# A change to a kernel

A Trainium2 kernel in raw Bass. Each change is traced through the code before it is run; then its result is given, and at the end why.

## The inputs

From the reference program:

~~~python
kernel_name = 'mk_gnn_preln_d1_gnn_r8_615f7c'
~~~

The reference program's inputs, by name, type and shape:

~~~text
x: float32 [1250, 768]
src: int32 [20000]
dst: int32 [20000]
edge_type_34: int32 [20000]
L0_gnn_W_rel: float32 [34, 768, 768]
L0_gnn_W_root: float32 [768, 768]
L0_gnn_b_rgcn: float32 [768]
L0_gnn_W_gcn: float32 [768, 768]
L0_gnn_b_gcn: float32 [768]
~~~

## The kernel

This version passes the check below. Parts that the changes do not touch are left out, as marked.

~~~python
import concourse.bass as bass
from concourse import mybir
from contextlib import ExitStack
def relational_gnn_kernel(
    nc: bass.Bass,
    x: bass.AP,
    src: bass.AP,
    dst: bass.AP,
    edge_type: bass.AP,
    W_rel: bass.AP,
    W_root: bass.AP,
    b_rgcn: bass.AP,
    W_gcn: bass.AP,
    b_gcn: bass.AP,
    out: bass.AP,
):
    f32, f32r, f16, i32 = mybir.dt.float32, mybir.dt.float32r, mybir.dt.float16, mybir.dt.int32
    ALU = mybir.AluOpType
    ACT = mybir.ActivationFunctionType
    AX = mybir.AxisListType
    P = 128
    N, D = x.shape
    E = src.shape[0]
    R = W_rel.shape[0]
    ND, NB = 125, 10
    EP, ET = 125, 160
    assert ND * NB == N and EP * ET == E
    RECIPROCAL = (1 << 20) // ND + 1
    assert N * RECIPROCAL < 1 << 24 and all(n * RECIPROCAL >> 20 == n // ND for n in range(N))
    KC = D // P
    HALF = D // 2
    BANK = 512
    G = R + NB
    MSG_TILES = (E + R * P) // P
    U = 6
    AGG_TILES = -(-((E + NB * (P - 1)) // P) // U) * U
    TW = 192
    assert MSG_TILES % 2 == 0 and max(MSG_TILES, AGG_TILES) < TW
    assert MSG_TILES * P + ET < 1 << 15
    LAYERS = R + 2
    WN = KC * D
    EPS = 1e-5
    EARLY = 2
    COLS = ET // (NB - EARLY)
    assert COLS * (NB - EARLY) == ET
    SURE_PAIRS = ET // 2
    assert 2 * SURE_PAIRS <= MSG_TILES and ET % 2 == 0 and (MSG_TILES - 2 * SURE_PAIRS) % NB == 0
    AGG_GROUPS = AGG_TILES // U
    SURE_GROUPS = -(-E // (U * P))
    LAYER, BLK, TOTAL, END = range(4)
    h_dram = nc.dram_tensor("h_rows", (N, D), f32, kind="Internal").ap()
    msg_dram = nc.dram_tensor("message_rows", (MSG_TILES * P, D), f32, kind="Internal").ap()
    inv_dram = nc.dram_tensor("inverse_counts", (N * R, 1), f32, kind="Internal").ap()
    xw_dram = nc.dram_tensor("xw_rows", (N, D), f32, kind="Internal").ap()
    def nodes(ap):
        return ap.rearrange("(b d) f -> d b f", b=NB)
    def weights(ap):
        return ap.rearrange("(c p) n -> p c n", c=KC)
    with ExitStack() as ctx:
        def sb(name, shape, dt):
            return ctx.enter_context(nc.sbuf_tensor(name, shape, dt))
        def sem(name):
            return ctx.enter_context(nc.semaphore(name))
        ring_at = -(-nc.sbuf_base // 32) * 32
        sb("ring_memory", [P, 5 * WN], f32)
        free_at = [ring_at + 8 * WN]
        def placed(name, shape, dt, size):
            here = free_at[0]
            free_at[0] += -(-size // 32) * 32
            assert free_at[0] <= ring_at + 16 * WN
            return nc.alloc_sbuf_tensor_at(name, shape, dt, offset=here)
        wr = nc.alloc_sbuf_tensor_at("w_ring", [P, 2, 2, KC, D], f32r, offset=ring_at)
        wraw = nc.alloc_sbuf_tensor_at("w_raw", [P, KC, D], f32, offset=ring_at + 16 * WN)
        rows6 = wraw
        xt = sb("x_nodes", [ND, NB, D], f32)
        acc = sb("acc", [ND, NB, D], f32)
        rows = [sb(f"h_gathered{u}", [P, D], f32) for u in range(2)]
        ahi = [sb(f"a_hi{u}", [P, KC, P], f32r) for u in range(2)]
        alo = [sb(f"a_lo{u}", [P, KC, P], f32r) for u in range(2)]
        ysb = [sb(f"y_out{u}", [P, D], f32) for u in range(2)]
        idx_src = sb("idx_src", [P, TW], i32)
        idx_cell = sb("idx_cell", [P, TW], i32)
        idx_msg = sb("idx_msg", [P, TW], i32)
        idx_xw = sb("idx_xw", [P, TW], i32)
        dloc = sb("dst_local", [P, TW], f32)
        ctrl = sb("ctrl", [1, 4, TW], i32)
        dinv = sb("dinv", [ND, NB], f32)
        degree = sb("degree_kept", [ND, NB], f32)
        ident = sb("identity", [P, P], f32)
        iota_i = sb("iota_i", [P, R * NB], i32)
        iota_f = sb("iota_f", [P, TW], f32)
        iota_h = sb("iota_h", [P, R * NB], f16)
        part_i = sb("part_i", [P, 1], i32)
        part_f = sb("part_f", [P, 1], f32)
        idxbuf = [sb(f"idxbuf{u}", [P, 1], i32) for u in range(U)]
        cellbuf = [sb(f"cellbuf{u}", [P, 1], i32) for u in range(2)]
        invbuf = [sb(f"invbuf{u}", [P, 1], f32) for u in range(2)]
        selector = [sb(f"selector{u}", [P, P], f32) for u in range(3)]
        psT = [ctx.enter_context(nc.psum_tensor(f"psT{u}", [P, 2 * BANK], f32)) for u in range(2)]
        psY = [ctx.enter_context(nc.psum_tensor(f"psY{u}", [P, 2 * BANK], f32)) for u in range(2)]
        def tview(u, m):
            return psT[u][:, 0:D].rearrange("p (c m) -> p c m", c=KC)[:, :, 0:m]
        def product_view(bank, m):
            return bank[0:m, :].rearrange("p (h n) -> p h n", h=2)[:, :, 0:HALF]
        def yview(u, m):
            return product_view(psY[u], m)
        def agg_psum(n):
            bank = (psY[0], psY[1], psT[0])[n]
            return bank[0:ND, :].rearrange("p (h n) -> p h n", h=2)[:, :, 0:HALF]
        def halves(ap):
            return ap.rearrange("p (h n) -> p h n", h=2)
        s_edges, s_x, s_bias = sem("edges_loaded"), sem("x_loaded"), sem("bias_loaded")
        s_iota = sem("iota_made")
        s_dve = sem("vector_step")
        s_zero, s_fill = sem("zero_rows_made"), sem("zero_rows_stored")
        s_stats, s_std, s_norm = sem("stats_ready"), sem("std_ready"), sem("norm_ready")
        s_h, s_hst = sem("h_ready"), sem("h_stored")
        s_pos, s_sums, s_ctrl = sem("places_ready"), sem("small_products_copied"), sem("control_table_ready")
        s_dp1, s_dist, s_hotd = sem("dst_numbers_ready"), sem("distances_ready"), sem("dst_in_block_onehots_ready")
        s_wload, s_whi, s_wlo = sem("w_loaded"), sem("w_hi_ready"), sem("w_lo_ready")
        s_dT, s_dhi, s_dlo = sem("dense_transposed"), sem("dense_hi"), sem("dense_lo")
        s_dprod, s_dev = sem("dense_product"), sem("dense_evacuated")
        s_sm_in, s_sm = sem("small_operand"), sem("small_product")
        s_hot, s_tab = sem("onehots_ready"), sem("onehots_used")
        s_hot2, s_tab2 = sem("dst_onehots_ready"), sem("dst_onehots_used")
        s_tables2 = sem("dst_tables_ready")
        s_inv, s_invst = sem("inverse_ready"), sem("inverse_stored")
        s_deg, s_sdeg = sem("degree_ready"), sem("sqrt_degree_ready")
        s_tables = sem("tables_ready")
        s_rowi, s_celli = sem("row_index_copied"), sem("cell_index_copied")
        s_xb, s_rb = sem("x_plus_bias"), sem("root_plus_bias")
        s_rows = [sem(f"rows_gathered{u}") for u in range(2)]
        s_invg = [sem(f"inverse_gathered{u}") for u in range(2)]
        s_T, s_hi, s_lo = sem("tile_transposed"), sem("tile_hi"), sem("tile_lo")
        s_prod, s_evac = sem("tile_product"), sem("tile_evacuated")
        s_yst = [sem(f"messages_stored{u}") for u in range(2)]
        s_g6 = [[sem(f"agg{ph}_gathered{u}") for u in range(U)] for ph in range(2)]
        s_ai = [sem(f"agg{ph}_index") for ph in range(2)]
        s_sel = [sem(f"agg{ph}_selector") for ph in range(2)]
        s_ap = [sem(f"agg{ph}_product") for ph in range(2)]
        s_aa = [sem(f"agg{ph}_added") for ph in range(2)]
        s_passed = sem("waits_passed")
        s_xw, s_xwst = sem("xw_ready"), sem("xw_stored")
        s_fin, s_out = sem("out_ready"), sem("out_stored")
        s_self = sem("start_sums_ready")
        prep = ctx.enter_context(ExitStack())
        def tmp(name, shape, dt):
            return prep.enter_context(nc.sbuf_tensor(name, shape, dt))
        edges_i = placed("edges_i", [EP, 3, ET], i32, 12 * ET)
        src_f, dst_f, rel_f, blk_f, dp1_f, cell_f = (
            placed(name, [EP, ET], f32, 4 * ET) for name in ("src_f", "dst_f", "rel_f", "blk_f", "dp1_f", "cell_f"))
        scan_at = free_at[0]
        scan = placed("group_scan", [EP, G * ET], mybir.dt.int16, 2 * G * ET)
        hot = placed("group_onehot", [EP, G, ET], mybir.dt.int16, 2 * G * ET)
        pos_at = free_at[0]
        pos_f = placed("pos_f", [EP, 2, ET], f32, 8 * ET)
        pos_i = placed("pos_i", [EP, 2, ET], i32, 8 * ET)
        DEEP = COLS // 2
        distance = rows[1][0:EP, :].bitcast(f16)[:, 0:DEEP * P].rearrange("p (k n) -> p k n", k=DEEP)
        lo_i = pos_f[:, :, :].bitcast(i32)
        lo_f = tmp("lo_f", [EP, 2, ET], f32)
        hi_f = tmp("hi_f", [EP, 2, ET], f32)
        edge_v = tmp("edge_values", [EP, 3, ET], f32)
        tot = tmp("totals", [EP, G], f32)
        tots = tmp("totals_scan", [EP, G], f32)
        delta = tmp("delta", [EP, G], f32)
        savec = tmp("first_column", [EP, G], f32)
        tri = tmp("tri", [P, P], f32)
        ones = tmp("ones", [P, P], f32)
        c128 = tmp("c128", [P, P], f32)
        mcol = tmp("mask_columns", [P, 8], f32)
        masks = tmp("masks", [G, 3, P], f32)
        ncol = tmp("group_sizes", [G, 4], f32)
        ncol_i = tmp("group_sizes_i", [G, 2], i32)
        sums = tmp("small_products", [1, 2, TW + 2 + NB], f32)
        upto = tmp("blocks_up_to", [G, NB], f32)
        tri_t = tmp("tri_tiles", [G, G], f32)
        cmpt = tmp("starts_compared", [G, 2, TW], f32)
        rel_t = tmp("rel_of_tile", [P, TW], f32)
        stats = tmp("bn_stats", [ND, 2, 6], f32)
        mv = tmp("mean_var", [ND, NB, 2], f32)
        nrm = tmp("norm", [ND, 3, NB], f32)
        brow, bgcn = ysb[0][0:ND, :], ysb[1][0:ND, :]
        free_at[0] = scan_at
        oh_d = placed("dst_onehots", [EP, 2, DEEP, P], f16, 4 * DEEP * P)
        oh_lo1 = [placed(f"oh_lo1{u}", [EP, P], f32, 4 * P) for u in range(DEEP)]
        oh_m1 = [placed(f"oh_m1{u}", [EP, MSG_TILES], f32, 4 * MSG_TILES) for u in range(DEEP)]
        oh_c = [placed(f"oh_c{u}", [EP, NB * R], f16, 2 * NB * R) for u in range(DEEP)]
        assert free_at[0] <= pos_at
        oh_lo2 = [tmp(f"oh_lo2{u}", [EP, P], f16) for u in range(2)]
        oh_m2 = [tmp(f"oh_m2{u}", [EP, 3, AGG_TILES], f16) for u in range(2)]
        word = tmp("table_words", [P, 5, TW], i32)
        cnt = tmp("cell_counts", [ND, NB, R], f32)
        inv = tmp("inverse", [ND, NB, R], f32)
        deg = tmp("degree", [ND, 3, NB], f32)
        block = ctx.enter_context(nc.Block())
        def first_pair(j):
            return isinstance(j, int) and j == 0
        def every_pair(eng, pair, between=None):
            pair(0)
            with eng.Fori(1, SURE_PAIRS) as j:
                pair(j)
            if between:
                between()
            total = tiles_done(eng)
            with eng.Fori(SURE_PAIRS, MSG_TILES // 2) as j:
                with eng.If(2 * j < total):
                    pair(j)
        def layer_of(eng, t):
            word = eng.value_load(ctrl[0:1, LAYER, bass.ds(t, 1)], min_val=0, max_val=4 * R - 1)
            return word // 4, (word // 2) % 2, word % 2
        def tiles_done(eng):
            return eng.value_load(ctrl[0:1, TOTAL, 0:1], min_val=2 * SURE_PAIRS, max_val=MSG_TILES)
        def later_groups(eng, group):
            with eng.Fori(1, SURE_GROUPS) as j:
                group(j)
            total = dst_tiles_done(eng)
            with eng.Fori(SURE_GROUPS, AGG_GROUPS) as j:
                with eng.If(U * j < total):
                    group(j)
        def dst_tiles_done(eng):
            return eng.value_load(ctrl[0:1, TOTAL, 1:2], min_val=U * SURE_GROUPS, max_val=AGG_TILES)
        def tiles_to_end(eng, b):
            if b == NB - 1:
                return dst_tiles_done(eng)
            return eng.value_load(ctrl[0:1, END, b:b + 1], min_val=1, max_val=AGG_TILES)
        @block.sync
        def _(sp):
            for n, a in enumerate((src, dst, edge_type)):
                sp.dma_start(edges_i[:, n, :], a.rearrange("(p t) -> p t", p=EP)).then_inc(s_edges, 16)
            sp.dma_start(xt[:, :, :], nodes(x)).then_inc(s_x, 16)
            sp.dma_start(wraw[:, :, :], weights(W_root)).then_inc(s_wload, 16)
            sp.dma_start(brow, b_rgcn.partition_broadcast(ND)).then_inc(s_bias, 16)
            sp.dma_start(bgcn, b_gcn.partition_broadcast(ND)).then_inc(s_bias, 16)
            def load_relation(r):
                sp.wait_ge(s_wlo, 2 * r + 2)
                sp.wait_ge(s_whi, 2 * r + 2)
                sp.dma_start(wraw[:, :, :],
                             W_rel[bass.ds(r, 1), :, :].rearrange("o (c p) n -> p (o c) n", c=KC)
                             ).then_inc(s_wload, 16)
            sp.wait_ge(s_hst, 16 * EARLY)
            load_relation(0)
            sp.wait_ge(s_zero, 1)
            part = (MSG_TILES - 2 * SURE_PAIRS) // NB * P
            spare = part * D // (P * P)
            for b in range(NB):
                sp.wait_ge(s_hst, 16 * (b + 1))
                at = 2 * SURE_PAIRS * P + b * part
                sp.dma_start(msg_dram[at:at + part, :].rearrange("r (k d) -> (r k) d", d=P)
                             .rearrange("(n p) d -> p n d", p=P),
                             selector[0][:, :].unsqueeze(1).broadcast_to((P, spare, P))).then_inc(s_fill, 16)
            with sp.Fori(1, R) as r:
                load_relation(r)
            sp.wait_ge(s_wlo, 2 * R + 2)
            sp.wait_ge(s_whi, 2 * R + 2)
            sp.dma_start(wraw[:, :, :], weights(W_gcn)).then_inc(s_wload, 16)
            for b in range(NB):
                sp.wait_ge(s_xw, b + 1)
                sp.dma_start(xw_dram[b * ND:(b + 1) * ND, :], acc[:, b, :]).then_inc(s_xwst, 16)
            for b in range(NB):
                sp.wait_ge(s_fin, b + 1)
                sp.dma_start(out[b * ND:(b + 1) * ND, :], acc[:, b, :]).then_inc(s_out, 16)
            sp.wait_ge(s_out, 16 * NB)
        @block.gpsimd
        def _(pool):
            nc.gpsimd.iota(iota_i[:, :], [[1, R * NB]], base=0, channel_multiplier=0).then_inc(s_iota, 1)
            nc.gpsimd.iota(part_i[:, :], [[0, 1]], base=0, channel_multiplier=1).then_inc(s_iota, 1)
            nc.gpsimd.memset(selector[0][:, :], 0.0).then_inc(s_zero, 1)
            for n in range(2):
                cs = slice(n * KC // 2, (n + 1) * KC // 2)
                pool.wait_ge(s_whi, n + 1)
                nc.gpsimd.tensor_tensor(wr[:, 0, 1, cs, :], wraw[:, cs, :], wr[:, 0, 0, cs, :].bitcast(f32),
                                        ALU.subtract).then_inc(s_wlo, 1)
            pool.wait_ge(s_bias, 32)
            for b in range(NB):
                pool.wait_ge(s_h, b + 1)
                nc.gpsimd.tensor_tensor(xt[:, b, :], xt[:, b, :], bgcn, ALU.add).then_inc(s_xb, 1)
                pool.wait_ge(s_dev, b + 1)
                nc.gpsimd.tensor_tensor(acc[:, b, :], acc[:, b, :], brow, ALU.add).then_inc(s_rb, 1)
            pool.wait_ge(s_tables, 1)
            pool.wait_ge(s_hst, 16 * NB)
            def gather_h(t, u):
                nc.gpsimd.tensor_copy(idxbuf[u][:, :], idx_src[:, bass.ds(t, 1)]).then_inc(s_rowi, 1)
                pool.wait_ge(s_rowi, t + 1)
                pool.sem_inc(s_passed)
                nc.gpsimd.indirect_dma_start(
                    rows[u][:, :], None, h_dram,
                    bass.IndirectOffsetOnAxis(idxbuf[u][:, 0:1], 0)).then_inc(s_rows[u], 16)
            def gather_inverse(t, u):
                nc.gpsimd.tensor_copy(cellbuf[u][:, :], idx_cell[:, bass.ds(t, 1)]).then_inc(s_celli, 1)
                pool.wait_ge(s_celli, t + 1)
                pool.sem_inc(s_passed)
                nc.gpsimd.indirect_dma_start(
                    invbuf[u][:, :], None, inv_dram,
                    bass.IndirectOffsetOnAxis(cellbuf[u][:, 0:1], 0)).then_inc(s_invg[u], 16)
            def pair(j):
                for u in range(2):
                    pool.wait_ge(s_T, 2 * j + (u + 1))
                    gather_h(2 * j + (u + 2), u)
                    if not first_pair(j):
                        pool.wait_ge(s_evac, 2 * j + (u - 1))
                        pool.sem_inc(s_passed)
                    gather_inverse(2 * j + u, u)
            for u in range(2):
                gather_h(u, u)
            pool.wait_ge(s_invst, 16)
            pool.wait_ge(s_fill, 16 * NB)
            every_pair(pool, pair)
            for ph, index, table in ((0, idx_msg, msg_dram), (1, idx_xw, xw_dram)):
                def copy_index(w, u):
                    nc.gpsimd.tensor_copy(idxbuf[u][:, :], index[:, bass.ds(w, 1)]).then_inc(s_ai[ph], 1)
                def gather_rows(w, u):
                    pool.wait_ge(s_ai[ph], w + 1)
                    pool.sem_inc(s_passed)
                    nc.gpsimd.indirect_dma_start(
                        rows6[:, u, :], None, table,
                        bass.IndirectOffsetOnAxis(idxbuf[u][:, 0:1], 0)).then_inc(s_g6[ph][u], 16)
                if ph == 0:
                    pool.wait_ge(s_tables2, 1)
                    for u in range(2):
                        pool.wait_ge(s_rows[u], tiles_done(pool) * 8 + 16)
                        pool.sem_inc(s_passed)
                else:
                    pool.wait_ge(s_ai[0], dst_tiles_done(pool) + 2)
                    pool.sem_inc(s_passed)
                copy_index(0, 0)
                copy_index(1, 1)
                if ph == 0:
                    for u in range(2):
                        pool.wait_ge(s_yst[u], tiles_done(pool) * 8)
                        pool.sem_inc(s_passed)
                    pool.wait_ge(s_whi, 2 * LAYERS)
                    pool.wait_ge(s_wlo, 2 * LAYERS)
                else:
                    pool.wait_ge(s_xwst, 16 * NB)
                for u in range(U):
                    gather_rows(u, u)
                    if u + 2 < U:
                        copy_index(u + 2, u + 2)
                def copy_ahead(j, u):
                    ahead = (u + 2) % U
                    pool.wait_ge(s_g6[ph][ahead], 16 * (j + (u + 2) // U))
                    pool.sem_inc(s_passed)
                    copy_index(U * j + (u + 2), ahead)
                copy_ahead(0, U - 2)
                copy_ahead(0, U - 1)
                def group(j):
                    for u in range(U):
                        pool.wait_ge(s_ap[ph], U * j + (u - U + 1))
                        gather_rows(U * j + u, u)
                        copy_ahead(j, u)
                later_groups(pool, group)
        @block.scalar
        def _(act):
            def split_hi(dest):
                for n in range(2):
                    cs = slice(n * KC // 2, (n + 1) * KC // 2)
                    nc.scalar.copy(dest(cs), wraw[:, cs, :]).then_inc(s_whi, 1)
            def distances(g):
                if not (isinstance(g, int) and g == 0):
                    act.wait_ge(s_hotd, g)
                for k in range(DEEP):
                    last = nc.scalar.activation(distance[:, k, :], iota_h[0:EP, 1:P + 1], ACT.Abs,
                                                bias=dp1_f[:, bass.ds(g * DEEP + k, 1)], scale=-1.0)
                last.then_inc(s_dist, 1)
            def in_block_onehots(g, half):
                act.wait_ge(s_dist, g + 1)
                nc.scalar.activation(oh_d[:, half, :, :], distance[:, :, :], ACT.Relu,
                                     bias=ones[0:EP, 0:1], scale=-1.0).then_inc(s_hotd, 1)
            act.wait_ge(s_dp1, 1)
            distances(0)
            act.wait_ge(s_wload, 16)
            split_hi(lambda cs: wr[:, 0, 0, cs, :])
            act.wait_ge(s_stats, 1)
            nc.scalar.activation(nrm[:, 0, :], nrm[:, 1, :], ACT.Sqrt).then_inc(s_std, 1)
            act.wait_ge(s_norm, 1)
            act.wait_ge(s_x, 16)
            def dense_hi(b, u):
                act.wait_ge(s_dT, b + 1)
                nc.scalar.copy(ahi[u][:, :, 0:ND], tview(0, ND)).then_inc(s_dhi, 1)
            def block_h(b):
                if not first_pair(b):
                    act.wait_ge(s_dT, b)
                    act.wait_ge(s_hst, 16 * b)
                nc.scalar.activation(rows[0][0:ND, :].unsqueeze(1), xt[:, bass.ds(b, 1), :], ACT.Relu,
                                     bias=nrm[:, 2, bass.ds(b, 1)],
                                     scale=nrm[:, 1, bass.ds(b, 1)]).then_inc(s_h, 1)
                act.wait_ge(s_h, b + 1)
                act.dma_start(h_dram[bass.ds(b * ND, ND), :], rows[0][0:ND, :]).then_inc(s_hst, 16)
            def root_out(b, bank):
                act.wait_ge(s_dprod, b + 1)
                nc.scalar.activation(acc[:, bass.ds(b, 1), :].rearrange("p o (h n) -> p (o h) n", h=2),
                                     product_view(bank, ND), ACT.Copy).then_inc(s_dev, 1)
            for b in range(EARLY):
                block_h(b)
                dense_hi(b, b)
            for b in range(EARLY):
                root_out(b, psT[1])
            def second_half(b):
                k = b - EARLY
                dense_hi(b, 0)
                if not (isinstance(k, int) and k == 0):
                    act.wait_ge(s_tab, k * COLS)
                distances(2 * k + 1)
                in_block_onehots(2 * k + 1, 1)
            def first_half(b):
                k = b - EARLY
                block_h(b)
                act.wait_ge(s_tab, k * COLS - DEEP)
                distances(2 * k)
                in_block_onehots(2 * k, 0)
                root_out(b - 1, psY[0])
            block_h(EARLY)
            act.wait_ge(s_pos, 1)
            in_block_onehots(0, 0)
            second_half(EARLY)
            with act.Fori(EARLY + 1, NB) as b:
                first_half(b)
                second_half(b)
            root_out(NB - 1, psY[0])
            act.wait_ge(s_wload, 32)
            act.wait_ge(s_tab, ET)
            split_hi(lambda cs: wr[:, 1, 0, cs, :])
            act.wait_ge(s_ctrl, 1)
            def tile_hi(t, u):
                act.wait_ge(s_T, t + 1)
                nc.scalar.copy(ahi[u][:, :, :], tview(0, P)).then_inc(s_hi, 1)
            def split_next_hi(t, very_first):
                rel, slot, first = layer_of(act, t)
                with act.If(first == 1):
                    if not very_first:
                        act.wait_ge(s_prod, t)
                    act.wait_ge(s_wload, rel * 16 + 48)
                    split_hi(lambda cs: wr[:, bass.ds(1 - slot, 1), 0, cs, :].rearrange("p o c n -> p (o c) n"))
            def tile_out(t, u, j):
                act.wait_ge(s_prod, t + 1)
                act.wait_ge(s_invg[u], 16 * j + 16)
                if not first_pair(j):
                    act.wait_ge(s_yst[u], 16 * j)
                nc.scalar.activation(halves(ysb[u][:, :]), yview(u, P), ACT.Copy,
                                     scale=invbuf[u][:, 0:1]).then_inc(s_evac, 1)
                act.wait_ge(s_evac, t + 1)
                act.dma_start(msg_dram[bass.ds(t * P, P), :], ysb[u][:, :]).then_inc(s_yst[u], 16)
            def pair(j):
                for u in range(2):
                    if not (first_pair(j) and u == 0):
                        act.wait_ge(s_prod, 2 * j + u)
                    tile_hi(2 * j + (u + 1), 1 - u)
                    split_next_hi(2 * j + u, first_pair(j) and u == 0)
                    tile_out(2 * j + u, u, j)
            tile_hi(0, 0)
            act.wait_ge(s_inv, 1)
            act.dma_start(inv_dram.rearrange("(b d r) o -> d b (r o)", b=NB, r=R),
                          inv[:, :, :]).then_inc(s_invst, 16)
            act.wait_ge(s_deg, 1)
            nc.scalar.activation(deg[:, 1, :], deg[:, 0, :], ACT.Sqrt).then_inc(s_sdeg, 1)
            every_pair(act, pair)
            def gcn_out(b):
                act.wait_ge(s_dprod, NB + b + 1)
                nc.scalar.activation(halves(acc[:, b, :]), yview(b % 2, ND), ACT.Copy,
                                     scale=dinv[:, b:b + 1]).then_inc(s_xw, 1)
            for b in range(NB):
                act.wait_ge(s_dT, NB + b + 1)
                if b >= 2:
                    act.wait_ge(s_dprod, NB + b - 1)
                nc.scalar.copy(ahi[b % 2][:, :, 0:ND], tview(1, ND)).then_inc(s_dhi, 1)
                if b:
                    gcn_out(b - 1)
            gcn_out(NB - 1)
            act.wait_ge(s_xwst, 16 * NB)
            for b in range(NB):
                act.wait_ge(s_aa[1], tiles_to_end(act, b))
                act.sem_inc(s_passed)
                nc.scalar.mul(acc[:, b, :], xt[:, b, :], dinv[:, b:b + 1]).then_inc(s_fin, 1)
        @block.vector
        def _(dve):
            chain = [0]
            V = nc.vector
            def step(ins):
                chain[0] += 1
                ins.then_inc(s_dve, 1)
                dve.wait_ge(s_dve, chain[0])
            def inverse_sqrt(y, v, root, t):
                step(V.reciprocal(root, root))
                step(V.tensor_tensor(t, root, root, ALU.mult))
                step(V.scalar_tensor_tensor(t, t, -0.5, v, ALU.mult, ALU.mult))
                step(V.tensor_scalar(t, t, 1.5, None, ALU.add))
                step(V.tensor_tensor(y, root, t, ALU.mult))
            dve.wait_ge(s_iota, 2)
            V.tensor_copy(part_f[:, :], part_i[:, :])
            V.tensor_copy(iota_h[:, :], iota_i[:, :])
            V.memset(ones[:, :], 1.0)
            V.memset(c128[:, :], float(P))
            step(V.tensor_copy(iota_f[:, :], iota_i[:, 0:TW]))
            V.tensor_scalar(tri[:, :], iota_f[:, 0:P], part_f[:, 0:1], None, ALU.is_gt)
            V.tensor_scalar(mcol[:, 0:1], part_f[:, :], 1.0, None, ALU.is_ge)
            V.tensor_scalar(mcol[:, 1:2], part_f[:, :], float(R), None, ALU.is_lt)
            V.tensor_scalar(mcol[:, 2:3], part_f[:, :], float(R + 1), None, ALU.is_ge)
            V.tensor_scalar(mcol[:, 5:6], part_f[:, :], float(R), None, ALU.is_ge)
            step(V.tensor_scalar(ident[:, :], iota_f[:, 0:P], part_f[:, 0:1], None, ALU.is_equal))
            V.tensor_scalar(masks[:, 0, :], ones[0:G, :], mcol[0:G, 0:1], mcol[0:G, 1:2], ALU.mult, ALU.mult)
            V.tensor_scalar(masks[:, 1, :], ones[0:G, :], mcol[0:G, 1:2], None, ALU.mult)
            V.tensor_scalar(masks[:, 2, :], ones[0:G, :], mcol[0:G, 2:3], None, ALU.mult)
            step(V.tensor_scalar(upto[:, :], tri[0:G, R + 1:R + 1 + NB], mcol[0:G, 5:6], None, ALU.mult))
            def split_lo(dest, layer2):
                for n in range(2):
                    cs = slice(n * KC // 2, (n + 1) * KC // 2)
                    dve.wait_ge(s_whi, layer2 + (n + 1))
                    if not isinstance(layer2, int):
                        dve.sem_inc(s_passed)
                    V.tensor_tensor(dest(1, cs), wraw[:, cs, :], dest(0, cs).bitcast(f32),
                                    ALU.subtract).then_inc(s_wlo, 1)
            def edges_to_float():
                dve.wait_ge(s_edges, 48)
                V.tensor_copy(src_f[:, :], edges_i[:, 0, :])
                V.tensor_copy(dst_f[:, :], edges_i[:, 1, :])
                step(V.tensor_copy(rel_f[:, :], edges_i[:, 2, :]))
            def node_block():
                step(V.tensor_scalar(pos_i[:, 0, :], dst_f[:, :], float(RECIPROCAL), None, ALU.mult))
                step(V.tensor_scalar(pos_i[:, 0, :], pos_i[:, 0, :], 20, None, ALU.arith_shift_right))
                step(V.tensor_copy(blk_f[:, :], pos_i[:, 0, :]))
                step(V.scalar_tensor_tensor(dp1_f[:, :], blk_f[:, :], -float(ND), dst_f[:, :],
                                            ALU.mult, ALU.add))
                V.scalar_tensor_tensor(cell_f[:, :], blk_f[:, :], float(R), rel_f[:, :], ALU.mult, ALU.add)
                step(V.tensor_scalar(dp1_f[:, :], dp1_f[:, :], 1.0, None, ALU.add))
                step(V.tensor_copy(edge_v[:, 2, :], src_f[:, :]))
                V.scalar_tensor_tensor(src_f[:, :], src_f[:, :], 2048.0, dst_f[:, :],
                                       ALU.mult, ALU.add).then_inc(s_dp1, 1)
            def dense_lo(b):
                dve.wait_ge(s_dhi, b + 1)
                u = b if isinstance(b, int) and b < EARLY else 0
                V.tensor_tensor(alo[u][:, :, 0:ND], tview(0, ND), ahi[u][:, :, 0:ND].bitcast(f32),
                                ALU.subtract).then_inc(s_dlo, 1)
            def relation_onehot():
                step(V.tensor_tensor(hot[:, 0:R, :], rel_f[:, :].unsqueeze(1).broadcast_to((EP, R, ET)),
                                     iota_f[0:EP, 0:R].unsqueeze(2).broadcast_to((EP, R, ET)), ALU.is_equal))
            def block_onehot():
                step(V.tensor_tensor(hot[:, R:G, :], blk_f[:, :].unsqueeze(1).broadcast_to((EP, NB, ET)),
                                     iota_f[0:EP, 0:NB].unsqueeze(2).broadcast_to((EP, NB, ET)), ALU.is_equal))
            def totals():
                part, width = hot, ET
                part3 = scan[:, :].rearrange("p (g t) -> p g t", g=G)
                while width % 2 == 0 and width > ET // 8:
                    width //= 2
                    step(V.tensor_tensor(part3[:, :, 0:width], part[:, :, 0:width],
                                         part[:, :, width:2 * width], ALU.add))
                    part = part3
                step(V.tensor_reduce(tot[:, :], part3[:, :, 0:width], AX.X, ALU.add))
                step(V.tensor_tensor_scan(tots[:, :], tot[:, :], tot[:, :], 0.0, ALU.add, ALU.max))
# ... lines 550 to 592 left out
            def sum_groups(at, n, out):
                odd = []
                while n > 1:
                    if n % 2:
                        odd.append(at + n - 1)
                    n //= 2
                    step(V.tensor_tensor(scan3[:, at:at + n, :], scan3[:, at:at + n, :],
                                         scan3[:, at + n:at + 2 * n, :], ALU.add))
                assert len(odd) == 1
                step(V.tensor_tensor(out, scan3[:, at, :], scan3[:, odd[0], :], ALU.add))
# ... lines 603 to 622 left out
            def onehots(c, u):
                def col(a):
                    return a[:, bass.ds(c, 1)]
                V.tensor_scalar(oh_lo1[u][:, :], iota_f[0:EP, 0:P], col(lo_f[:, 0, :]), None, ALU.is_equal)
                V.tensor_scalar(oh_m1[u][:, :], iota_f[0:EP, 0:MSG_TILES], col(hi_f[:, 0, :]),
                                col(src_f[:, :]), ALU.is_equal, ALU.mult)
                V.tensor_scalar(oh_c[u][:, :], iota_h[0:EP, :], col(cell_f[:, :]), None,
                                ALU.is_equal).then_inc(s_hot, 1)
            AHEAD = 3
# ... lines 632 to 637 left out
            def dst_onehots(c, u):
                def col(a):
                    return a[:, bass.ds(c, 1)]
                V.tensor_scalar(oh_lo2[u][:, :], iota_h[0:EP, 0:P], col(lo_f[:, 1, :]), None, ALU.is_equal)
                for n in range(3):
                    last = V.tensor_scalar(oh_m2[u][:, n, :], iota_h[0:EP, 0:AGG_TILES], col(hi_f[:, 1, :]),
                                           col(edge_v[:, n, :]), ALU.is_equal, ALU.mult)
                last.then_inc(s_hot2, 1)
            def root_block(b, peeled):
                for i in range(COLS):
                    c = (b - EARLY) * COLS + i
                    if not (peeled and i < DEEP):
                        dve.wait_ge(s_tab, (b - EARLY) * COLS + (i - DEEP + 1))
                    if not (peeled and i < AHEAD):
                        onehots(c, i % DEEP)
                    if i == 7:
                        dense_lo(b)
            root_block(EARLY, True)
            with dve.Fori(EARLY + 1, NB) as b:
                root_block(b, False)
            V.tensor_copy(ctrl[0:1, BLK, :], sums[0:1, 1, 0:TW])
# ... lines 659 to 663 left out
            step(V.tensor_scalar(ctrl[0:1, TOTAL, 0:1], sums[0:1, 1, TW:TW + 1], 1.0,
                                 float(2 * SURE_PAIRS), ALU.add, ALU.max))
            step(V.tensor_scalar(ctrl[0:1, TOTAL, 0:1], ctrl[0:1, TOTAL, 0:1], 1, 1,
                                 ALU.arith_shift_right, ALU.logical_shift_left))
            V.tensor_scalar(ctrl[0:1, END, 0:NB], sums[0:1, 1, TW + 2:TW + 2 + NB], 1.0, None,
                            ALU.max)
            step(V.tensor_scalar(tots[0:1, 0:AGG_GROUPS], iota_f[0:1, 0:AGG_GROUPS], float(U), None, ALU.mult))
            step(V.tensor_scalar(tots[0:1, 0:AGG_GROUPS], tots[0:1, 0:AGG_GROUPS], sums[0:1, 1, TW + 1:TW + 2],
                                 None, ALU.is_lt))
            step(V.tensor_reduce(savec[0:1, 1:2], tots[0:1, 0:AGG_GROUPS], AX.X, ALU.add))
            V.tensor_scalar(ctrl[0:1, TOTAL, 1:2], savec[0:1, 1:2], float(U), float(U * SURE_GROUPS),
                            ALU.mult, ALU.max).then_inc(s_ctrl, 1)
            for a in (idx_src, idx_cell, idx_msg, idx_xw):
                V.memset(a[:, :], 0)
            step(V.memset(dloc[:, :], -1.0))
            dve.wait_ge(s_tab, ET)
            M = MSG_TILES
            step(V.tensor_copy(word[:, 0, 0:M], psT[1][:, 0:M]))
            V.tensor_scalar(idx_src[:, 0:M], word[:, 0, 0:M], 11, None, ALU.arith_shift_right).then_inc(s_tables, 1)
            step(V.tensor_scalar(word[:, 1, 0:M], word[:, 0, 0:M], 2047, None, ALU.bitwise_and))
            V.scalar_tensor_tensor(idx_cell[:, 0:M], word[:, 1, 0:M], float(R), rel_t[:, 0:M],
                                   ALU.mult, ALU.add)
            split_lo(lambda part, cs: wr[:, 1, part, cs, :], 2)
            def tile_lo(t, u):
                dve.wait_ge(s_hi, t + 1)
                V.tensor_tensor(alo[u][:, :, :], tview(0, P), ahi[u][:, :, :].bitcast(f32),
                                ALU.subtract).then_inc(s_lo, 1)
            def split_next_lo(t):
                rel, slot, first = layer_of(dve, t)
                with dve.If(first == 1):
                    split_lo(lambda part, cs: wr[:, bass.ds(1 - slot, 1), part, cs, :]
                             .rearrange("p o c n -> p (o c) n"), 2 * rel + 4)
            columns = [True]
            def pair(j):
                for u in range(2):
                    tile_lo(2 * j + (u + 1), 1 - u)
                    if columns[0]:
                        if not first_pair(j):
                            dve.wait_ge(s_tab2, 2 * j + (u - 1))
                        dst_onehots(2 * j + u, u)
                    split_next_lo(2 * j + u)
            def unpack():
                columns[0] = False
                A = AGG_TILES
# ... lines 708 to 724 left out
            V.reciprocal(inv[:, :, :], inv[:, :, :]).then_inc(s_inv, 1)
            every_pair(dve, pair, unpack)
            def aggregate(ph, into):
                def select(w, u):
                    V.tensor_scalar(selector[u][:, :], iota_f[:, 0:P], dloc[:, bass.ds(w, 1)], None,
                                    ALU.is_equal).then_inc(s_sel[ph], 1)
                def add(w, u):
                    blk = dve.value_load(ctrl[0:1, BLK, bass.ds(w, 1)], min_val=0, max_val=NB - 1)
                    dve.wait_ge(s_ap[ph], w + 1)
                    if not (isinstance(w, int) and w == 0):
                        dve.wait_ge(s_aa[ph], w)
                    sums = into[:, bass.ds(blk, 1), :].rearrange("p o (h n) -> p (o h) n", h=2)
                    V.tensor_tensor(sums, agg_psum(u), sums, ALU.add).then_inc(s_aa[ph], 1)
                select(0, 0)
                select(1, 1)
                for w in range(U):
                    select(w + 2, (w + 2) % 3)
                    add(w, w % 3)
                def group(j):
                    for u in range(U):
                        select(U * j + (u + 2), (u + 2) % 3)
                        add(U * j + u, u % 3)
                later_groups(dve, group)
            dve.wait_ge(s_rb, NB)
            dve.wait_ge(s_fill, 16 * NB)
            aggregate(0, acc)
            step(V.tensor_tensor(deg[:, 1, :], degree[:, :], dinv[:, :], ALU.mult))
            def sums_start(b):
                dve.wait_ge(s_xw, b + 1)
                V.scalar_tensor_tensor(xt[:, b, :], xt[:, b, :], deg[:, 1, b:b + 1], acc[:, b, :],
                                       ALU.mult, ALU.add).then_inc(s_self, 1)
            dve.wait_ge(s_xb, NB)
            for b in range(NB):
                dve.wait_ge(s_dhi, NB + b + 1)
# ... lines 759 to 767 left out
        def _(pe):
            mm = nc.tensor.matmul
            def transpose_block(source, u):
                for c in range(KC):
                    last = nc.tensor.transpose(tview(u, ND)[:, c, :], source[:, c * P:(c + 1) * P],
                                               ident[0:ND, 0:ND])
                last.then_inc(s_dT, 1)
            def product(a, m, w_hi, w_lo, bank, hs=(0, 1)):
                for h in hs:
                    o = bank[0:m, h * BANK:h * BANK + HALF]
                    for c in range(KC):
                        hi, lo = ahi[a][:, c, 0:m], alo[a][:, c, 0:m]
                        mm(o, hi, w_hi(c, h), start=(c == 0), stop=False)
                        mm(o, hi, w_lo(c, h), start=False, stop=False)
                        last = mm(o, lo, w_hi(c, h), start=False, stop=(c == KC - 1))
                return last
            def static_w(slot, part):
                return lambda c, h: wr[:, slot, part, c, h * HALF:(h + 1) * HALF]
# ... lines 786 to 792 left out
            for b in range(EARLY):
# ... lines 794 to 796 left out
                if b == 0:
                    pe.wait_ge(s_wlo, 2)
                else:
                    pe.wait_ge(s_dev, b)
                product(b, ND, static_w(0, 0), static_w(0, 1), psT[1]).then_inc(s_dprod, 1)
# ... lines 802 to 811 left out
            def move(k, i, start):
                pe.wait_ge(s_hot, k * COLS + (i + 1))
                u = i % DEEP
                if u == 0:
                    pe.wait_ge(s_hotd, 2 * k + (i // DEEP + 1))
                mm(psT[1][:, 0:MSG_TILES], oh_lo1[u][:, :], oh_m1[u][:, :], start=start, stop=False,
                   skip_group_check=True)
                mm(psT[1][:, BANK:BANK + NB * R], oh_d[:, i // DEEP, u, :], oh_c[u][:, :], start=start,
                   stop=False, skip_group_check=True).then_inc(s_tab, 1)
# ... lines 821 to 835 left out
            root_block(EARLY, True)
            with pe.Fori(EARLY + 1, NB) as b:
                root_block(b, False)
            def dst_move(c, u, start, stop):
                pe.wait_ge(s_hot2, c + 1)
                mm(psT[1][:, 0:3 * AGG_TILES], oh_lo2[u][:, :],
                   oh_m2[u][:, :, :].rearrange("p v t -> p (v t)"), start=start, stop=stop,
                   skip_group_check=True).then_inc(s_tab2, 1)
            def tile_transpose(t, u, count):
                pe.wait_ge(s_rows[u], 16 * count)
                for c in range(KC):
                    last = nc.tensor.transpose(tview(0, P)[:, c, :], rows[u][:, c * P:(c + 1) * P], ident[:, :])
                last.then_inc(s_T, 1)
            def tile_product(t, u):
                rel, slot, _ = layer_of(pe, t)
                pe.wait_ge(s_wlo, 2 * rel + 4)
                part = [wr[:, bass.ds(slot, 1), k, :, :].rearrange("p o c n -> p (o c) n") for k in range(2)]
                product(u, P, lambda c, h: part[0][:, c, h * HALF:(h + 1) * HALF],
                        lambda c, h: part[1][:, c, h * HALF:(h + 1) * HALF], psY[u]).then_inc(s_prod, 1)
            columns = [True]
            def pair(j):
                for u in range(2):
                    pe.wait_ge(s_lo, 2 * j + (u + 1))
                    tile_transpose(2 * j + (u + 1), 1 - u, j + (1 + u))
                    if not first_pair(j):
                        pe.wait_ge(s_evac, 2 * j + (u - 1))
                    tile_product(2 * j + u, u)
                    if columns[0]:
                        dst_move(2 * j + u, u, first_pair(j) and u == 0, False)
            def columns_done():
                columns[0] = False
            pe.wait_ge(s_tables, 1)
            tile_transpose(0, 0, 1)
            every_pair(pe, pair, columns_done)
            pe.wait_ge(s_evac, tiles_done(pe))
            def aggregate(ph):
                def sums(w, u, count):
                    pe.wait_ge(s_sel[ph], w + 1)
                    pe.wait_ge(s_g6[ph][u], 16 * count)
                    for h in range(2):
                        last = mm(agg_psum(u % 3)[:, h, :], selector[u % 3][:, 0:ND],
                                  rows6[:, u, :][:, h * HALF:(h + 1) * HALF], start=True, stop=True)
                    last.then_inc(s_ap[ph], 1)
                for u in range(U):
                    if u >= 3:
                        pe.wait_ge(s_aa[ph], u - 2)
                    sums(u, u, 1)
                def group(j):
                    for u in range(U):
                        pe.wait_ge(s_aa[ph], U * j + (u - 2))
                        sums(U * j + u, u, j + 1)
                later_groups(pe, group)
            aggregate(0)
            slot = (R + 1) % 2
            pe.wait_ge(s_aa[0], tiles_to_end(pe, 0))
            transpose_block(acc[:, 0, :], 1)
            pe.wait_ge(s_aa[0], dst_tiles_done(pe))
            for b in range(NB):
                pe.wait_ge(s_dlo, NB + b + 1)
# ... lines 895 to 901 left out
_INS = ['x', 'src', 'dst', 'edge_type_34', 'L0_gnn_W_rel', 'L0_gnn_W_root', 'L0_gnn_b_rgcn', 'L0_gnn_W_gcn',
        'L0_gnn_b_gcn']
_OUTS = [((1250, 768), 'float32')]
def kernel(**inputs):
# ... lines 906 to 911 left out
    for name in _INS:
        a = _np.ascontiguousarray(inputs[name])
        arrays[f"in_{name}_dram"] = a
        args.append(nc.dram_tensor(f"in_{name}_dram", a.shape, _mybir.dt.from_np(a.dtype), kind="ExternalInput").ap())
    for i, (shape, dtype) in enumerate(_OUTS):
        dt = _mybir.dt.from_np(_np.dtype(dtype))
        args.append(nc.dram_tensor(f"out_{i}_dram", shape, dt, kind="ExternalOutput").ap())
# ... lines 919 to 923 left out
~~~

## The check

Each version is built for the chip and then run in the instruction-level simulator with its race detector on. The run must end, and the outputs must be finite and agree with the reference within bounds. A version can fail by a data race, a semaphore race, a deadlock, NaN or inf, wrong values, a read of memory that it has not written, or a refusal by the build. The simulator fills memory that was never written with NaN and refuses most reads of bytes that still belong to an earlier tile.

## Change 1, to the kernel above

~~~diff
--- before.py
+++ after.py
@@ -92,8 +92,6 @@
         iota_h = sb("iota_h", [P, R * NB], f16)
         part_i = sb("part_i", [P, 1], i32)
         part_f = sb("part_f", [P, 1], f32)
-        idxbuf = [sb(f"idxbuf{u}", [P, 1], i32) for u in range(U)]
-        cellbuf = [sb(f"cellbuf{u}", [P, 1], i32) for u in range(2)]
         invbuf = [sb(f"invbuf{u}", [P, 1], f32) for u in range(2)]
         selector = [sb(f"selector{u}", [P, P], f32) for u in range(3)]
         psT = [ctx.enter_context(nc.psum_tensor(f"psT{u}", [P, 2 * BANK], f32)) for u in range(2)]
@@ -127,7 +125,6 @@
         s_inv, s_invst = sem("inverse_ready"), sem("inverse_stored")
         s_deg, s_sdeg = sem("degree_ready"), sem("sqrt_degree_ready")
         s_tables = sem("tables_ready")
-        s_rowi, s_celli = sem("row_index_copied"), sem("cell_index_copied")
         s_xb, s_rb = sem("x_plus_bias"), sem("root_plus_bias")
         s_rows = [sem(f"rows_gathered{u}") for u in range(2)]
         s_invg = [sem(f"inverse_gathered{u}") for u in range(2)]
@@ -135,7 +132,6 @@
         s_prod, s_evac = sem("tile_product"), sem("tile_evacuated")
         s_yst = [sem(f"messages_stored{u}") for u in range(2)]
         s_g6 = [[sem(f"agg{ph}_gathered{u}") for u in range(U)] for ph in range(2)]
-        s_ai = [sem(f"agg{ph}_index") for ph in range(2)]
         s_sel = [sem(f"agg{ph}_selector") for ph in range(2)]
         s_ap = [sem(f"agg{ph}_product") for ph in range(2)]
         s_aa = [sem(f"agg{ph}_added") for ph in range(2)]
@@ -280,76 +276,58 @@
             pool.wait_ge(s_tables, 1)
             pool.wait_ge(s_hst, 16 * NB)
             def gather_h(t, u):
-                nc.gpsimd.tensor_copy(idxbuf[u][:, :], idx_src[:, bass.ds(t, 1)]).then_inc(s_rowi, 1)
-                pool.wait_ge(s_rowi, t + 1)
-                pool.sem_inc(s_passed)
                 nc.gpsimd.indirect_dma_start(
                     rows[u][:, :], None, h_dram,
-                    bass.IndirectOffsetOnAxis(idxbuf[u][:, 0:1], 0)).then_inc(s_rows[u], 16)
+                    bass.IndirectOffsetOnAxis(idx_src[:, t:t + 1], 0)).then_inc(s_rows[u], 16)
             def gather_inverse(t, u):
-                nc.gpsimd.tensor_copy(cellbuf[u][:, :], idx_cell[:, bass.ds(t, 1)]).then_inc(s_celli, 1)
-                pool.wait_ge(s_celli, t + 1)
-                pool.sem_inc(s_passed)
                 nc.gpsimd.indirect_dma_start(
                     invbuf[u][:, :], None, inv_dram,
-                    bass.IndirectOffsetOnAxis(cellbuf[u][:, 0:1], 0)).then_inc(s_invg[u], 16)
+                    bass.IndirectOffsetOnAxis(idx_cell[:, t:t + 1], 0)).then_inc(s_invg[u], 16)
             def pair(j):
                 for u in range(2):
                     pool.wait_ge(s_T, 2 * j + (u + 1))
                     gather_h(2 * j + (u + 2), u)
                     if not first_pair(j):
                         pool.wait_ge(s_evac, 2 * j + (u - 1))
-                        pool.sem_inc(s_passed)
                     gather_inverse(2 * j + u, u)
             for u in range(2):
                 gather_h(u, u)
             pool.wait_ge(s_invst, 16)
             pool.wait_ge(s_fill, 16 * NB)
-            every_pair(pool, pair)
+            for j in range(SURE_PAIRS):
+                pair(j)
+            total = tiles_done(pool)
+            for j in range(SURE_PAIRS, MSG_TILES // 2):
+                with pool.If(2 * j < total):
+                    pair(j)
             for ph, index, table in ((0, idx_msg, msg_dram), (1, idx_xw, xw_dram)):
-                def copy_index(w, u):
-                    nc.gpsimd.tensor_copy(idxbuf[u][:, :], index[:, bass.ds(w, 1)]).then_inc(s_ai[ph], 1)
                 def gather_rows(w, u):
-                    pool.wait_ge(s_ai[ph], w + 1)
-                    pool.sem_inc(s_passed)
                     nc.gpsimd.indirect_dma_start(
                         rows6[:, u, :], None, table,
-                        bass.IndirectOffsetOnAxis(idxbuf[u][:, 0:1], 0)).then_inc(s_g6[ph][u], 16)
+                        bass.IndirectOffsetOnAxis(index[:, w:w + 1], 0)).then_inc(s_g6[ph][u], 16)
+                def group(j):
+                    for u in range(U):
+                        pool.wait_ge(s_ap[ph], U * j + (u - U + 1))
+                        gather_rows(U * j + u, u)
                 if ph == 0:
                     pool.wait_ge(s_tables2, 1)
-                    for u in range(2):
-                        pool.wait_ge(s_rows[u], tiles_done(pool) * 8 + 16)
-                        pool.sem_inc(s_passed)
-                else:
-                    pool.wait_ge(s_ai[0], dst_tiles_done(pool) + 2)
-                    pool.sem_inc(s_passed)
-                copy_index(0, 0)
-                copy_index(1, 1)
-                if ph == 0:
                     for u in range(2):
                         pool.wait_ge(s_yst[u], tiles_done(pool) * 8)
                         pool.sem_inc(s_passed)
                     pool.wait_ge(s_whi, 2 * LAYERS)
                     pool.wait_ge(s_wlo, 2 * LAYERS)
                 else:
+                    pool.wait_ge(s_ap[0], dst_tiles_done(pool))
+                    pool.sem_inc(s_passed)
                     pool.wait_ge(s_xwst, 16 * NB)
                 for u in range(U):
                     gather_rows(u, u)
-                    if u + 2 < U:
-                        copy_index(u + 2, u + 2)
-                def copy_ahead(j, u):
-                    ahead = (u + 2) % U
-                    pool.wait_ge(s_g6[ph][ahead], 16 * (j + (u + 2) // U))
-                    pool.sem_inc(s_passed)
-                    copy_index(U * j + (u + 2), ahead)
-                copy_ahead(0, U - 2)
-                copy_ahead(0, U - 1)
-                def group(j):
-                    for u in range(U):
-                        pool.wait_ge(s_ap[ph], U * j + (u - U + 1))
-                        gather_rows(U * j + u, u)
-                        copy_ahead(j, u)
-                later_groups(pool, group)
+                for j in range(1, SURE_GROUPS):
+                    group(j)
+                dst_total = dst_tiles_done(pool)
+                for j in range(SURE_GROUPS, AGG_GROUPS):
+                    with pool.If(U * j < dst_total):
+                        group(j)
         @block.scalar
         def _(act):
             def split_hi(dest):
@@ -454,6 +432,8 @@
                           inv[:, :, :]).then_inc(s_invst, 16)
             act.wait_ge(s_deg, 1)
             nc.scalar.activation(deg[:, 1, :], deg[:, 0, :], ACT.Sqrt).then_inc(s_sdeg, 1)
+            act.wait_ge(s_rb, NB)
+            act.wait_ge(s_xb, NB)
             every_pair(act, pair)
             def gcn_out(b):
                 act.wait_ge(s_dprod, NB + b + 1)
~~~

### Trace

1. Hunks in order.
 - Allocation: `idxbuf[0..5]` and `cellbuf[0..1]` go.
 - Semaphores: `s_rowi`, `s_celli` and `s_ai` go.
 - Pool body, message part: `gather_h` and `gather_inverse` take offsets directly from `idx_src[:, t:t + 1]` and `idx_cell[:, t:t + 1]`. The copies, their waits and some `sem_inc(s_passed)` go. `every_pair` becomes Python loops with an If per late pair.
 - Pool body, aggregation: offsets come from `index[:, w:w + 1]`. `copy_ahead` with its `s_g6` waits, the closing `s_rows` waits and the `s_ai[0]` wait go. `s_ap[0] >= dst_tiles_done` arrives before phase 1, and the groups are unrolled.
 - Scalar: `s_rb >= NB` and `s_xb >= NB` are added before `every_pair`.

2. Sizes. N=1250, D=768, E=125*160=20000. The printed asserts and `edge_type_34` fit R=34: MSG_TILES=(20000+4352)//128=190, and (190-160)%10=0. AGG_TILES is 168, AGG_GROUPS 28, SURE_PAIRS 80 and SURE_GROUPS 27. Allocation only shrinks, so space needs no sum.

3. Do the column reads stay in bounds and initialised? The last pair, j=94, calls `gather_h(2*94+3)`, which is column 191 of TW=192. `V.memset(a[:, :], 0)` covers all four tables, followed by `step(...)`, and only columns 0..189 of `idx_src` are rewritten. Columns 190 and 191 hold 0, a valid row. Phase indices reach 27*6+5=167. No access leaves the table.

4. Who writes the tables before a DMA reads them? The write of `idx_src` carries `.then_inc(s_tables, 1)`, and Pool waits `s_tables, 1` before `gather_h(0,0)`. `idx_cell` is written on Vector before the reciprocal that carries `s_inv`; Scalar waits `s_inv`, stores the inverses with `s_invst`, and Pool waits `s_invst, 16` before any `gather_inverse`. `idx_msg` and `idx_xw` lie behind `s_tables2`; their writes are in left-out lines (unpack), but the wait stands at the same place as before. The printed lines never rewrite a table afterwards, so a late offset read meets no new writer.

5. Is the offset operand legal? The old operand was an int32 [P,1] tensor in SBUF, and the new one is an int32 [128,1] column with static start 4*t bytes and a row pitch of 192 elements. It starts at a multiple of 4 and takes its partitions from dim 0, as the Trainium skill's SBUF page asks. The skill does not say that an offset list must be a whole tensor. A small builder risk remains.

6. Rows slots. Tile 0 goes to `rows[0]` and tile 1 to `rows[1]`. At j=0,u=0 Pool waits `s_T>=1` (tile 0 transposed), then gathers tile 2 into `rows[0]`. At j=40,u=1 it waits `s_T>=82`, so tile 81 is transposed, and tile 83 overwrites slot 1. PE had waited `s_rows[u]` for the old gather before transposing, so one gather per semaphore is in flight.

7. First use of `rows[0]` and `rows[1]`: dense staging and `distance` lived there. Did the removed copy order those? The `s_hst>=160` wait covers the stores. `s_tables` follows Vector's `s_tab>=ET`, which PE raises after the dense transposes and after its `s_hotd` waits on the distance readers. Both waits stand directly before the first DMA, so the copy was not needed.

8. Inverse slots. For j=1,u=0 Pool waits `s_evac>=1`, so tile 0 has been evacuated; for j=94,u=1 it waits `s_evac>=188`, and tile 187 is the previous slot-1 user (0-based, the 188th). `tile_out` waits `s_invg[u] >= 16*j+16` before the activation. The dropped `sem_inc(s_passed)` feeds no wait in the printed lines, and these waits now have constant values.

9. What did the removed compute copies prove? A wait on `s_rowi` or `s_celli` also followed completion of Pool's earlier adds. `brow` and `bgcn` are `ysb[0]` and `ysb[1]`, read by those adds, while `tile_out` writes `ysb[u]`. A DMA issued from Pool now says nothing about a prior Pool add. Does this leave a race on `ysb`? The new `act.wait_ge(s_rb, NB)` and `act.wait_ge(s_xb, NB)` precede `every_pair(act, pair)`. Each add carries an increment, 10 per semaphore, so both buffers are released before the first overwrite.

10. Can those two waits block for ever? Pool's adds need `s_bias`, `s_h` up to 10 and `s_dev` up to 10. All are issued earlier on Scalar, `root_out(NB - 1, ...)` being the last. Nothing Pool needs for them lies behind the new waits, so no cycle forms.

11. Pool's other early outputs: the memset of `selector[0]` is waited by sync through `s_zero`, and Vector waits `s_fill` before its first `select`. The `wr` low half has PE's `s_wlo>=2` and sync's reload wait. `acc` has Vector's `s_rb`, and `xt` has its `s_xb`. The iotas have `s_iota`. None depended on the removed copies.

12. Phase 0 start. `rows6` is `wraw`; Pool still waits `s_whi` and `s_wlo` at 2*LAYERS=72, so both splits have finished with W_gcn. `s_yst[u] >= total*8` equals 16*(total/2), all message stores. `s_fill` was awaited earlier. The gathers 0..5 use distinct slots and semaphores.

13. Groups. j=1,u=0 waits `s_ap>=1`; j=14,u=3 waits 84-2=82, which is tile 81, the slot's former user 87-6; j=27,u=5 waits 162. PE waits `s_g6[ph][u]` before each product, so the old write landed first. The loss of the `s_g6` waits in `copy_ahead` frees only an index buffer that no longer exists.

14. Phase change. TOTAL[1] is a multiple of 6, at least 162, and PE runs exactly that many tiles in phase 0, so `s_ap[0]` reaches the waited value. All reads of `rows6` are then over, and `s_xwst>=160` gives the rows of `xw_dram`. PE's phase 0 products need nothing from Pool's phase 1.

15. Control flow. Does `2 * j < total` work with an integer left side? It reflects onto the loaded value; the builder's handling is not shown. Ifs run for j=80..94 and for j=27 only, and every engine uses the same totals. `first_pair(j)` gives True only for integer 0, so Pool waits from j=1 on as before.

16. The removed `s_rows[u] >= total*8+16`: the surplus gathers are tiles total and total+1. PE waits for the first in its look-ahead transpose. The second, into `rows[1]`, now has no waiter. Does anybody reuse `rows[1]` or `idx_src` afterwards? No printed line does, and the gather is issued long before the final stores. It leaves only an unawaited completion, with no competing access.

17. Weighing. No certain fault emerged. The riskiest new relation is Scalar's overwrite of `ysb` against Pool's bias adds, closed by the `s_rb` and `s_xb` waits. Smaller doubts are the unawaited last gather and the column offset form. The forecast is that the version passes.

Verdict before the run: it passes the check (chance of passing: 83 in 100).

### Result

The version passed the check. It also gave the right result on a Trainium2 chip.

## Why change 1 passed

A near version failed with a data race:

~~~text
RaceCondition: Single-core race (core 0)
WRITE(y_out0) without proper synchronization with prior op READ(y_out0) which is Pool instruction #30, but this WRITE is only synchronized with Pool instructions through #10.
Prior Instruction I-239 :  PL TensorTensor wait:S[dense_evacuated]>=10 out=[dt.float32@acc_set+6912:[[7680, 125], [1, 768]]] in=[dt.float32@acc_set+6912:[[7680, 125], [1, 768]], dt.float32@y_out0_set:[[768, 125], [1, 768]]] op=AluOpType.add  update:S[root_plus_bias]++1
[cut]
~~~

From that version to this one:

~~~diff
--- before.py
+++ after.py
@@ -433,4 +433,6 @@
             act.wait_ge(s_deg, 1)
             nc.scalar.activation(deg[:, 1, :], deg[:, 0, :], ACT.Sqrt).then_inc(s_sdeg, 1)
+            act.wait_ge(s_rb, NB)
+            act.wait_ge(s_xb, NB)
             every_pair(act, pair)
             def gcn_out(b):
~~~

The easiest thing to break was the first overwrite of `ysb[0]` and `ysb[1]` by `tile_out`. Those buffers are also `brow` and `bgcn`, which Pool reads in its twenty bias adds.

In the kernel before the change, `gather_h` and `gather_inverse` put a Pool `tensor_copy` after the adds and waited on `s_rowi` or `s_celli` before each DMA. Scalar's `act.wait_ge(s_invg[u], 16 * j + 16)` therefore also showed the adds finished. The change removes those copies and waits. A gather issued from Pool then proves that the gather itself landed, but not that the adds before it finished.

The near version lacks only `act.wait_ge(s_rb, NB)` and `act.wait_ge(s_xb, NB)`. Its message names a WRITE of `y_out0` against Pool instruction #30, a TensorTensor reading `y_out0_set` with `wait:S[dense_evacuated]>=10`. That is the last `acc` add, and the write was ordered with Pool only through #10. The matching overlap on `y_out1` is likely; the message does not name it.

With both waits, Scalar holds until 10 increments of each semaphore, which ride on the adds themselves. The rule, that a semaphore on the producing instruction signals its completion, is in the Trainium skill's PSUM page. The message confirms that the remaining waits did not give this order.

The trace in hindsight. The forecast was right. Step 9 decided it: it saw that the removed copies had carried the order of the adds and named both new waits.

Step 10 is false in "All are issued earlier on Scalar": `s_bias` is raised by two DMAs on sync, `sp.dma_start(brow, ...)` and `sp.dma_start(bgcn, ...)`. They precede sync's first wait, so the conclusion of no cycle stands.

The result settles step 5's doubt about a column slice as offset operand and step 15's about `2 * j < total` in unrolled code. Step 16's unawaited last gather raised no complaint.

Step 4 for `s_tables2` and step 7 for the dense transposes rested partly on left-out lines.

To carry over. When compute copies and their waits are removed between an engine's earlier reads and its DMAs, list which other engine relied on a DMA semaphore to learn that those reads had finished, and check that each reused buffer has a wait that covers those reads.
